# A change to a kernel

A Trainium2 kernel in raw Bass. Each change is traced through the code before it is run; then its result is given, and at the end why.

## The inputs

From the reference program:

~~~python
kernel_name = 'mk_conv_seq_d2_conv_nchw256_r2_6fe9de'
~~~

The reference program's inputs, by name, type and shape:

~~~text
x: float32 [8, 128, 32, 32]
L0_conv_norm_w: float32 [128]
L0_conv_norm_b: float32 [128]
L0_conv_wq: float32 [128, 128]
L0_conv_bq: float32 [128]
L0_conv_wk: float32 [128, 128]
L0_conv_bk: float32 [128]
L0_conv_wv: float32 [128, 128]
L0_conv_bv: float32 [128]
L0_conv_wp: float32 [128, 128]
L0_conv_bp: float32 [128]
L1_conv_w1: float32 [49, 32]
L1_conv_b1: float32 [32]
L1_conv_w2: float32 [32, 3]
L1_conv_b2: float32 [3]
L1_conv_wr: float32 [128, 128]
~~~

## The kernel

This version passes the check below. Parts that the changes do not touch are left out, as marked.

~~~python
from contextlib import ExitStack
import numpy as np
import concourse.bass as bass
from concourse import mybir
F32 = mybir.dt.float32
F32R = mybir.dt.float32r
ALU = mybir.AluOpType
ACT = mybir.ActivationFunctionType
AX = mybir.AxisListType
B, C, SIDE = 8, 128, 32
N = SIDE * SIDE
P = 128
HALF = 512
TILES = N // P
# ... lines 15 to 18 left out
NK = TAPS * TAPS
KEPS = 1e-8
NZ = 7
CH = 16 * NZ
NF = (NK + 1) // 2
UA = 2 * CH + 2 * NF
UB = 4 * NZ
UR = UA + TILES * UB
UW = TILES * UA + UB
HID = 32
PAIRS = (NK + 1) // 2
BATCHES = ((0, B - 2), (B - 2, B))
T_U1, T_U2, T_PR, T_EX, T_COS = 0, HALF, 2 * HALF, 2 * HALF + 2 * P, 2 * HALF + 2 * P + 2 * CH
T_END = T_COS + N
def shape_tables():
# ... lines 34 to 81 left out
    gam3 = np.zeros((NK, 2 * PAIRS * NK))
    gam3[:, :NK * NK] = np.stack([np.kron(o[a], o[b]).real for a, b in taps]).reshape(NK, -1)
    misc = np.zeros((P, M_END))
    c0 = 0
    misc[:, :P] = eye
    misc[:, P:2 * P] = np.kron(np.eye(GROUPS), np.full((C // GROUPS,) * 2, GROUPS / C))
    c0 = 2 * P
# ... lines 89 to 104 left out
    misc[:NK, c0] = misc[NK:2 * NK, c0 + 1] = 1
    f = np.float32
    return {"ana": ana.astype(f), "syn": syn.astype(f), "gam": gam.astype(f),
            "gam3": gam3.astype(f), "misc": misc.astype(f)}
# ... lines 109 to 119 left out
GAM = 2 * NZ * CH
def attention_filter_kernel(nc, x, norm_w, norm_b, wq, bq, wk, bk, wv, bv, wp, bp, w1, b1, w2, b2,
                            wr, ana, syn, gam, gam3, misc, out):
    x_v = x.rearrange("b c h w -> b c (h w)")
    out_v = out.rearrange("b c h w -> c b (h w)")
    with ExitStack() as ctx:
        def sb(name, shape, dt=F32):
            return ctx.enter_context(nc.sbuf_tensor(name, shape, dt))
        def sem(name):
            return ctx.enter_context(nc.semaphore(name))
        X = sb("X", [P, B * N])
        T = sb("T", [P, N])
# ... lines 132 to 135 left out
        E = sb("E", [P, 4 * N])
# ... lines 137 to 139 left out
        R = sb("R", [P, B * UR])
# ... lines 141 to 143 left out
        WRAW = E[:, 0:5 * P].rearrange("p (i c) -> p i c", i=5)
# ... lines 145 to 159 left out
        K = sb("K", [NK, 2 * B])
        G3S = sb("G3S", [2 * NK, P])
        PS = ctx.enter_context(nc.psum_tensor("PS", [P, 8 * HALF], F32))
        eye = MISC[:, M_EYE:M_EYE + P]
        avg = MISC[:, M_AVG:M_AVG + P]
        QI, KI, VI, RI_ = 0, 1, 2, 3
        def s_bank(t):
            return PS[:, (t % 2) * N:(t % 2 + 1) * N]
# ... lines 168 to 174 stand in the diff
        GH, GL = QH[:, 0:4 * CH], QL[:, 0:4 * CH]
        V3H, V3L = QH[:, 4 * CH:4 * CH + P], QL[:, 4 * CH:4 * CH + P]
        KBH, KBL = QH[:, 4 * CH + P:4 * CH + 2 * P], QL[:, 4 * CH + P:4 * CH + 2 * P]
        G0 = 4 * CH + 2 * P
        GCH, GCL = QH[0:CH, G0:G0 + B * 4 * NZ], QL[0:CH, G0:G0 + B * 4 * NZ]
        ZH, ZL = KH, KL
        GAMS, GAM3S = E[0:NK, 0:GAM], E[0:NK, GAM:GAM + 2 * PAIRS * NK]
        KHAT, ZF = SYN[:, 0:N], SYN[:, N:2 * N]
        G3C = SYN[0:2 * NK, 2 * N:2 * N + B * PAIRS]
        RST = T[:, 0:4 * CH]
# ... lines 185 to 202 stand in the diff
        block = ctx.enter_context(nc.Block())
        def passes(hi1, lo1, hi2, lo2):
            return ((hi1, hi2), (hi1, lo2), (lo1, hi2))
        def attention(run, eng):
            run(0, True, False, True)
            with eng.Fori(1, B - 1) as b:
                run(b, True, True, True)
# ... lines 210 to 223 stand in the diff
        def _(sp):
            sp.dma_start(X[:, 0:N], x_v[0]).then_inc(s["d_x0"], 16)
            sp.dma_start(MISC[:], misc).then_inc(s["d_misc"], 16)
            for i, w in enumerate((wq, wk, wv, wp, wr)):
                sp.dma_start(WRAW[:, i, :], w).then_inc(s["d_w"], 16)
            for b in range(1, B):
                sp.dma_start(X[:, b * N:(b + 1) * N], x_v[b]).then_inc(s["d_xs"], 16)
            sp.dma_start(SYN[:], syn).then_inc(s["d_syn"], 16)
# ... lines 232 to 238 stand in the diff
                    .then_inc(s["d_out"], 16)
            sp.wait_ge(s["d_out"], 16 * B)
        @block.tensor
        def _(pe):
            def mm(o, a, b_, start, stop):
                return pe.matmul(o, a, b_, start=start, stop=stop)
            pe.wait_ge(s["d_misc"], 16)
            pe.wait_ge(s["d_w"], 16 * 5)
            for slot, i in enumerate((0, 1, 3, 4)):
                ins = pe.transpose(bank(MISC_BANK)[:, slot * P:(slot + 1) * P], WRAW[:, i, :], eye)
            ins.then_inc(s["p_wt"], 1)
            pe.wait_ge(s["v_wpt"], 1)
            pe.wait_ge(s["d_vec"], 16 * 6)
            mm(bank(PV_BANK)[:, 0:P], WRAW[:, 2, :], WPT, True, True)
            mm(bank(PV_BANK)[:, P:P + 1], WPT, VEC[:, 4:5], True, True).then_inc(s["p_bvp"], 1)
            def group_norm(cols, n):
                lo, hi = cols
                pe.wait_ge(s["v_gn"], 6 * n + 1)
                mm(bank(PV_BANK)[:, 256:256 + hi - lo], avg, MV[:, lo:hi, 0], True, True)\
                    .then_inc(s["p_gn1"], 1)
                pe.wait_ge(s["v_gn"], 6 * n + 3)
                mm(bank(PV_BANK)[:, 288:288 + hi - lo], avg, GD[:, lo:hi], True, True)\
# ... lines 261 to 263 left out
            def project(w, bias_sem, base):
                for h in range(2):
                    o = PS[:, base + h * HALF:base + (h + 1) * HALF]
                    for n, (a, r) in enumerate(passes(WH[:, w, :], WL[:, w, :],
                                                      HNH[:, h * HALF:(h + 1) * HALF],
                                                      HNL[:, h * HALF:(h + 1) * HALF])):
                        ins = mm(o, a, r, n == 0, n == 2)
                    ins.then_inc(s[bias_sem], 1)
            def scores(b, t):
                q0 = slice(t * P, (t + 1) * P)
                for n, (a, r) in enumerate(passes(QH[:, q0], QL[:, q0], KH, KL)):
                    for h in range(2):
                        ins = mm(s_bank(t)[:, h * HALF:(h + 1) * HALF], a,
                                 r[:, h * HALF:(h + 1) * HALF], n == 0, n == 2)
                ins.then_inc(s["p_s"], 1)
            def transposes(b, t, after_first=True):
                pe.wait_ge(s["g_scl"], TILES * b + t + 1)
                for k in range(2):
                    if after_first:
                        pe.wait_ge(s["v_lo"], 2 * (TILES * b + t) + k - 1)
                    for j in range(4):
                        c0 = (t % 4) * N + (4 * k + j) * P
                        ins = pe.transpose(bank(ET_BANK + k)[:, j * P:(j + 1) * P],
                                           E[:, c0:c0 + P], eye)
                    ins.then_inc(s["p_tr"], 1)
            def values(b, h, c, first=False):
# ... lines 290 to 297 left out
                for j in (2 * c, 2 * c + 1):
                    e0 = (h * TILES + j) * HALF
                    for n, (a, r) in enumerate(passes(VH[:, j, :], VL[:, j, :],
                                                      ETH[:, e0:e0 + HALF], ETL[:, e0:e0 + HALF])):
                        ins = mm(bank(PV_BANK), a, r, j == 0 and n == 0, j == TILES - 1 and n == 2)
                if c == 3:
                    ins.then_inc(s["p_pv"], 1)
            def x1_transposes(p, h):
                pe.wait_ge(s["v_x1"], 2 * p + h + 1)
                for j in range(4):
                    c0 = h * HALF + j * P
                    ins = pe.transpose(bank(MISC_BANK)[:, j * P:(j + 1) * P], T[:, c0:c0 + P], eye)
                ins.then_inc(s["p_xt"], 1)
            def project_v(b, h):
                for j in range(4):
                    t0 = (4 * h + j) * P
                    for n, (a, r) in enumerate(passes(HNH[:, t0:t0 + P], HNL[:, t0:t0 + P],
                                                      WH[:, VI, :], WL[:, VI, :])):
                        ins = mm(bank(MISC_BANK)[:, j * P:(j + 1) * P], a, r, n == 0, n == 2)
                ins.then_inc(s["p_v"], 1)
            def analysis(p):
                pe.wait_ge(s["v_xl"], 2 * p + 2)
                pe.wait_ge(s["g_al"], 1)
                for t in range(TILES):
                    u = slice(t * UA, (t + 1) * UA)
                    for n, (a, r) in enumerate(passes(XTH[:, t, :], XTL[:, t, :],
                                                      ANH[:, u], ANL[:, u])):
                        mm(bank(MISC_BANK)[:, 0:UA], a, r, t == 0 and n == 0,
                           t == TILES - 1 and n == 2)
                u = slice(TILES * UA, UW)
                for t in range(TILES):
                    o = bank(MISC_BANK)[:, UA + t * UB:UA + (t + 1) * UB]
                    for n, (a, r) in enumerate(passes(XTH[:, t, :], XTL[:, t, :],
                                                      ANH[:, u], ANL[:, u])):
                        ins = mm(o, a, r, n == 0, n == 2)
                ins.then_inc(s["p_u"], 1)
            def rt(n, again):
                pe.wait_ge(s["g_rst"], 2 * n + 2)
                if again:
                    pe.wait_ge(s["v_rtl"], n)
                for i in range(4):
                    ins = pe.transpose(bank(4)[0:CH, i * P:(i + 1) * P],
                                       RST[:, i * CH:(i + 1) * CH], eye)
                ins.then_inc(s["p_rt"], 1)
            def r3(n, mixed=True):
                pe.wait_ge(s["v_rtl"], n + 1)
                if mixed:
                    pe.wait_ge(s["v_o"], 2 * n - 2)
                m = 0
                for c in range(2):
                    w = slice(T_PR + c * P, T_PR + (c + 1) * P)
                    d_ = slice((2 + c) * P, (3 + c) * P)
                    for a, r in passes(SYH[0:CH, w], SYL[0:CH, w], RTH[0:CH, d_], RTL[0:CH, d_]):
                        ins = mm(bank(5)[:, 0:P], a, r, m == 0, m == 5)
                        m += 1
                ins.then_inc(s["p_r3"], 1)
            def v3(n):
                pe.wait_ge(s["a_r3"], n + 1)
                pe.wait_ge(s["v_g3s"], n + 1)
                mm(bank(5)[:, P:2 * P], G3S[:], R3S, True, True).then_inc(s["p_v3"], 1)
            def vt(n):
                pe.wait_ge(s["v_v3l"], n + 1)
                pe.wait_ge(s["v_gh"], 2 * n + 2)
                for i in range(4):
                    d_ = slice(i * P, (i + 1) * P)
                    g = slice(i * CH, (i + 1) * CH)
                    jobs = list(passes(GH[0:CH, g], GL[0:CH, g], RTH[0:CH, d_], RTL[0:CH, d_]))
                    if i >= 2:
                        w = slice(T_EX + (i - 2) * CH, T_EX + (i - 1) * CH)
                        jobs += passes(SYH[0:NK, w], SYL[0:NK, w], V3H[0:NK, :], V3L[0:NK, :])
                    for m, (a, r) in enumerate(jobs):
                        ins = mm(bank(6)[0:CH, d_], a, r, m == 0, m == len(jobs) - 1)
                ins.then_inc(s["p_vt"], 1)
# ... lines 371 to 380 stand in the diff
                for m, (a, r) in enumerate(passes(KBH[0:NK, :], KBL[0:NK, :],
                                                  SYH[0:NK, w], SYL[0:NK, w])):
                    ins = mm(bank(2 + h), a, r, m == 0, m == 2)
                ins.then_inc(s["p_kh"], 1)
            def z(b, h):
# ... lines 386 to 388 left out
                for a, r in passes(VTH[0:CH, d_], VTL[0:CH, d_], SYH[0:CH, T_U2:T_U2 + HALF],
                                   SYL[0:CH, T_U2:T_U2 + HALF]):
# ... lines 391 to 393 left out
                for i in range(2):
                    d_ = slice(i * P, (i + 1) * P)
                    for a, r in passes(VTH[0:CH, d_], VTL[0:CH, d_], SYH[0:CH, w], SYL[0:CH, w]):
                        jobs.append((grid[:, :, 16 * i:16 * (i + 1)], a,
                                     r.rearrange("c (h w) -> c h w", w=16)))
                for m, (o, a, r) in enumerate(jobs):
                    ins = mm(o, a, r, m == 0, m == len(jobs) - 1)
# ... lines 401 to 411 stand in the diff
                pe.wait_ge(s["a_mag"], g + 1)
                for b in range(lo, hi):
                    ins = mm(small_bank[0:NF, b:b + 1], R[:, b * UR + 2 * CH + NF:b * UR + UA],
                             MISC[:, M_MEAN:M_MEAN + 1], True, True)
                ins.then_inc(s["p_c25"], 1)
            def hidden(g):
                lo, hi = BATCHES[g]
                pe.wait_ge(s["v_c25"], g + 1)
                mm(small_bank[0:HID, lo:hi], W1S[:], C25[:, lo:hi], True, True)\
                    .then_inc(s["p_hid"], 1)
            def parameters(g):
                lo, hi = BATCHES[g]
                pe.wait_ge(s["v_hid"], g + 1)
                for j in range(3):
                    ins = mm(small_bank[0:NK, 32 + j * B + lo:32 + j * B + hi], W2R[:, j, :],
                             HIDV[:, lo:hi], True, True)
                ins.then_inc(s["p_par"], 1)
            def kernel_sum(g):
                lo, hi = BATCHES[g]
                pe.wait_ge(s["a_ex"], g + 1)
                mm(small_bank[0:NK, 64 + lo:64 + hi], MISC[0:NK, M_ONES:M_ONES + NK],
                   ML[:, ML_K, lo:hi], True, True).then_inc(s["p_sum"], 1)
            def kernel_transposed(g):
                lo, hi = BATCHES[g]
# ... lines 436 to 457 stand in the diff
                if cur:
                    pe.wait_ge(s["g_hl"], b + 1)
                    if prev:
# ... lines 461 to 467 left out
                for t in range(TILES):
# ... lines 469 to 479 left out
                    if prev:
                        if t == 0 and not cur:
                            transposes(p, 6)
                            values(p, 0, 2)
                            pe.wait_ge(s["a_ur"], b)
# ... lines 485 to 487 left out
                        if t == 1:
# ... lines 489 to 492 left out
                            if drain:
                                kernel_transposed(0)
                        if t == 2:
                            values(p, 1, 0)
                            pe.wait_ge(s["a_ur"], b)
                            if last:
                                pe.wait_ge(s["v_hid"], 1)
                            if drain:
                                pe.wait_ge(s["v_k"], 2)
# ... lines 502 to 516 stand in the diff
                                pe.wait_ge(s["v_xl"], 2 * p + 1)
                            if last:
                                pe.wait_ge(s["v_par"], 3)
                            project_v(b, 0)
# ... lines 521 to 525 left out
                    if t == 6:
                        if prev:
                            if cur:
                                pe.wait_ge(s["v_vl"], 2 * b + 2)
                            else:
# ... lines 531 to 537 stand in the diff
                                pe.wait_ge(s["d_mlp"], 16 * 4)
                                mm(bank(PV_BANK)[0:NF, 320:320 + HID],
                                   MISC[0:NK, M_SEL:M_SEL + NF], W1[:], True, True)\
                                    .then_inc(s["p_w1s"], 1)
                                pe.wait_ge(s["v_w1s"], 1)
                            values(b, 0, 0, first=not prev)
                    if t == 7:
                        if prev:
                            analysis(p)
# ... lines 547 to 570 stand in the diff
                    pe.wait_ge(s["v_o"], 1)
                    kernel_sum(1)
# ... lines 573 to 593 stand in the diff
            for i, v in enumerate((norm_w, norm_b, bq, bk, bv, bp)):
                act.dma_start(VEC[:, i:i + 1], v.rearrange("(c a) -> c a", a=1))\
                    .then_inc(s["d_vec"], 16)
            act.dma_start(R[:, 0:UW], ana).then_inc(s["d_ana"], 16)
            act.dma_start(W1[:], w1).then_inc(s["d_mlp"], 16)
            act.dma_start(B1[:], b1.rearrange("(c a) -> c a", a=1)).then_inc(s["d_mlp"], 16)
            act.dma_start(W2[:], w2).then_inc(s["d_mlp"], 16)
            act.dma_start(B2[:], b2.rearrange("(a c) -> a c", a=1).broadcast_to([NK, 3]))\
                .then_inc(s["d_mlp"], 16)
# ... lines 603 to 608 left out
            act.wait_ge(s["d_ana"], 16)
            act.activation(ANH[:, 0:UA], R[:, 0:UA], ACT.Copy).then_inc(s["a_ur"], 1)
            act.activation(ANH[:, UA:UW], R[:, UA:UW], ACT.Copy).then_inc(s["a_ah"], 1)
            def project_hi(dst, base, bias, done, out_sem, b):
                for h in range(2):
                    act.wait_ge(s[done], 2 * b + h + 1)
                    act.activation(dst[:, h * HALF:(h + 1) * HALF],
                                   PS[:, base + h * HALF:base + (h + 1) * HALF], ACT.Identity,
# ... lines 617 to 634 left out
            def k_hi(n):
                act.wait_ge(s["v_k"], 1 if isinstance(n, int) and n < BATCHES[0][1] else 3)
                if is_later(n):
                    act.wait_ge(s["p_kh"], 2 * n)
                act.activation(KBH[0:NK, :], K[:, bass.ds(n, 1)].broadcast_to([NK, P]), ACT.Copy)\
                    .then_inc(s["a_kbh"], 1)
            def khat_copy(n, h):
                act.wait_ge(s["p_kh"], 2 * n + h + 1)
                if is_later(n):
                    act.wait_ge(s["g_kx"], 2 * n + h - 1)
                act.activation(KHAT[:, h * HALF:(h + 1) * HALF], bank(2 + h), ACT.Copy)\
                    .then_inc(s["a_kh2"], 1)
# ... lines 647 to 652 left out
            def rt_hi(n):
                copy(RTH[0:CH, :], bank(4, HALF, CH), "p_rt", n + 1, "a_rth")
            def r3_copy(n):
                copy(R3S, bank(5, P, 2 * NK), "p_r3", n + 1, "a_r3")
            def v3_hi(n):
                copy(V3H[0:NK, :], PS[0:NK, 5 * HALF + P:5 * HALF + 2 * P], "p_v3", n + 1, "a_v3h")
            def vt_hi(n):
                copy(VTH[0:CH, :], bank(6, HALF, CH), "p_vt", n + 1, "a_vth")
            def magnitudes(g):
                lo, hi = BATCHES[g]
                act.wait_ge(s["v_m2"], 2 * g + 2)
                act.activation(FR[:, lo:hi, NF:2 * NF], FR[:, lo:hi, 0:NF], ACT.Sqrt)\
                    .then_inc(s["a_mag"], 1)
            def lambda_1(g):
                lo, hi = BATCHES[g]
                act.wait_ge(s["v_par"], 3 * g + 3)
                act.activation(ML[:, ML_LAM, lo:hi], ML[:, ML_P2, lo:hi], ACT.Exp)\
                    .then_inc(s["a_lam"], 1)
            def unnormalised(g):
                lo, hi = BATCHES[g]
                act.wait_ge(s["v_ex"], g + 1)
# ... lines 674 to 680 stand in the diff
                p = b - 1
                last, drain = cur and not nxt, not cur
                if drain:
                    unnormalised(0)
                    act.wait_ge(s["g_one"], 3)
# ... lines 686 to 693 left out
                for t in range(TILES):
# ... lines 695 to 704 left out
                    if drain and t == 1:
                        act.wait_ge(s["d_syn"], 16)
                        act.wait_ge(s["p_pv"], 2 * p + 1)
                        act.activation(SYH, SYN[:], ACT.Copy).then_inc(s["a_sh"], 1)
# ... lines 709 to 718 left out
                            misc_hi(VH[:, 4:8, :], "p_v", 2 * b + 2, "a_vh")
                    if drain and t == 5:
                        rt_hi(0)
                    if prev:
# ... lines 723 to 740 stand in the diff
            def step(i, more):
                if more:
                    rt_hi(i + 1)
                if is_step(i, 1):
                    unnormalised(1)
                if more:
                    r3_copy(i + 1)
                z_hi(i, 0)
                if more:
                    v3_hi(i + 1)
                z_hi(i, 1)
                if more:
                    khat_copy(i + 1, 0)
                    khat_copy(i + 1, 1)
                if is_step(i, 0):
                    lambda_1(1)
                if more > 1:
# ... lines 758 to 765 stand in the diff
            TT, TS, STT = dve.tensor_tensor, dve.tensor_scalar, dve.scalar_tensor_tensor
            def stats(b):
                for h in range(2):
                    dve.bn_stats(STAT[:, b, 6 * h:6 * h + 6],
# ... lines 770 to 774 left out
            def gn_step(ins):
                gn[0] += 1
                ins.then_inc(s["v_gn"], 1)
# ... lines 778 to 781 left out
            def group_norm(cols, n):
# ... lines 783 to 789 left out
                gn_step(TT(GD[:, lo:hi], GS[:, lo:hi], MV[:, lo:hi, 1], ALU.add))
                dve.wait_ge(s["p_gn2"], n + 1)
                gn_step(TS(GS[:, lo:hi], gv, GN_EPS, None, ALU.add))
                dve.wait_ge(s["g_gn"], n + 1)
                gn_step(TS(GA[:, lo:hi], GD[:, lo:hi], VEC[:, 0:1], None, ALU.mult))
                TT(GS[:, lo:hi], GM[:, lo:hi], MV[:, lo:hi, 0], ALU.add).then_inc(s["v_bqs"], 1)
# ... lines 796 to 798 left out
                gn_step(TS(GB[:, lo:hi], GS[:, lo:hi], -1.0, VEC[:, 1:2], ALU.mult, ALU.add))
            dve.wait_ge(s["d_x0"], 16)
# ... lines 801 to 815 left out
            dve.wait_ge(s["d_vec"], 16 * 6)
            TT(BVP[:], bank(PV_BANK)[:, P:P + 1], VEC[:, 5:6], ALU.add).then_inc(s["v_bvp"], 1)
# ... lines 818 to 821 left out
            def hn(b):
                TS(T[:], X[:, bass.ds(b * N, N)], GA[:, bass.ds(b, 1)], GB[:, bass.ds(b, 1)],
                   ALU.mult, ALU.add).then_inc(s["v_t"], 1)
            hn(0)
            dve.wait_ge(s["v_bvp"], 1)
            def project_lo(dst, hi, base, bias, done, out_sem, b):
                for h in range(2):
                    d_ = slice(h * HALF, (h + 1) * HALF)
                    dve.wait_ge(s[done], 2 * b + h + 1)
                    STT(out=dst[:, d_], in0=PS[:, base + h * HALF:base + (h + 1) * HALF],
                        scalar=bias, in1=hi[:, d_].bitcast(F32), op0=ALU.add, op1=ALU.subtract)\
# ... lines 833 to 855 left out
            def residual(p, h):
                dve.wait_ge(s["p_pv"], 2 * p + h + 1)
                STT(out=T[:, h * HALF:(h + 1) * HALF], in0=bank(PV_BANK), scalar=BVP[:, 0:1],
                    in1=X[:, bass.ds(p * N + h * HALF, HALF)], op0=ALU.add, op1=ALU.add)\
# ... lines 860 to 863 left out
            def g3_copy(n):
                if is_later(n):
                    dve.wait_ge(s["p_v3"], n)
                TT(G3S[:, 0:2 * PAIRS].rearrange("p (c j) -> p c j", j=2),
                   G3C[:, bass.ds(n * PAIRS, PAIRS)].rearrange("p (c j) -> p c j", j=1)
                   .broadcast_to([2 * NK, PAIRS, 2]),
                   MISC[0:2 * NK, M_PAIR:M_PAIR + 2].rearrange("p (c j) -> p c j", c=1)
                   .broadcast_to([2 * NK, PAIRS, 2]), ALU.mult).then_inc(s["v_g3s"], 1)
            def k_lo(n):
                lo(KBL[0:NK, :], K[:, bass.ds(n, 1)].broadcast_to([NK, P]), KBH[0:NK, :],
                   "a_kbh", n + 1, "v_kbl")
            def g_full(n, dst, blocks):
                if is_later(n):
                    dve.wait_ge(s["p_vt"], n)
                gc = blocks[:, bass.ds(n * 4 * NZ, 4 * NZ)].bitcast(F32)
                TT(dst[0:CH, :].rearrange("p (c w q) -> p c w q", c=4, w=16),
                   gc.rearrange("p (c a q) -> p c a q", c=4, a=1).broadcast_to([CH, 4, 16, NZ]),
                   MISC[0:CH, M_MASK:M_MASK + 16].rearrange("p (c w q) -> p c w q", c=1, q=1)
                   .broadcast_to([CH, 4, 16, NZ]), ALU.mult).then_inc(s["v_gh"], 1)
            def rt_lo(n):
                lo(RTL[0:CH, :], bank(4, HALF, CH), RTH[0:CH, :], "a_rth", n + 1, "v_rtl")
            def v3_lo(n):
                lo(V3L[0:NK, :], PS[0:NK, 5 * HALF + P:5 * HALF + 2 * P], V3H[0:NK, :],
                   "a_v3h", n + 1, "v_v3l")
            def vt_lo(n):
                lo(VTL[0:CH, :], bank(6, HALF, CH), VTH[0:CH, :], "a_vth", n + 1, "v_vtl")
            def z_sum(b, h):
                d_ = slice(h * HALF, (h + 1) * HALF)
                dve.wait_ge(s["p_z"], 2 * b + h + 1)
                dve.wait_ge(s["g_kx"], 2 * b + h + 1)
                TT(ZF[:, d_], bank(h), ZF[:, d_], ALU.add).then_inc(s["v_z"], 1)
# ... lines 895 to 901 stand in the diff
                ml[0] += 1
                ins.then_inc(s["v_ml"], 1)
            def settle():
                dve.wait_ge(s["v_ml"], ml[0])
# ... lines 906 to 909 left out
            def squares(g):
                lo_, hi_ = BATCHES[g]
                dve.wait_ge(s["a_ur"], hi_ + 1)
                fr = FR[:, lo_:hi_]
                TT(fr, fr, fr, ALU.mult).then_inc(s["v_m2"], 1)
                dve.wait_ge(s["v_m2"], 2 * g + 1)
                TT(fr[:, :, 0:NF], fr[:, :, 0:NF], fr[:, :, NF:2 * NF], ALU.add)\
                    .then_inc(s["v_m2"], 1)
            def centre_mean(g):
                lo_, hi_ = BATCHES[g]
                dve.wait_ge(s["p_c25"], g + 1)
                dve.tensor_copy(C25[:, lo_:hi_], small_bank[0:NF, lo_:hi_]).then_inc(s["v_c25"], 1)
            def relu(g):
                lo_, hi_ = BATCHES[g]
                dve.wait_ge(s["p_hid"], g + 1)
                TS(HIDV[:, lo_:hi_], small_bank[0:HID, lo_:hi_], B1[:, 0:1], 0.0, ALU.add,
                   ALU.max).then_inc(s["v_hid"], 1)
            def params(g):
                g0[:] = BATCHES[g]
                dve.wait_ge(s["p_par"], g + 1)
                for j, row in enumerate((ML_P, ML_P + 1, ML_P2)):
                    TS(ML[:, row, g0[0]:g0[1]],
                       small_bank[0:NK, 32 + j * B + g0[0]:32 + j * B + g0[1]], B2[:, j:j + 1],
                       None, ALU.add).then_inc(s["v_par"], 1)
                dve.wait_ge(s["v_par"], 3 * g + 3)
            def direction(g):
# ... lines 936 to 949 left out
                small(TT(p1, p1, wide(ML_TINY, 2), ALU.add))
# ... lines 951 to 953 left out
                TT(m(ML_N2), m(ML_SQ), m(ML_SQ + 1), ALU.add).then_inc(s["v_n2"], 1)
# ... lines 955 to 958 left out
                small(TS(m(ML_SGN), m(ML_SGN), 2.0, -1.0, ALU.mult, ALU.add))
            def half_angle(g):
                g0[:] = BATCHES[g]
                dve.wait_ge(s["g_nr"], g + 1)
                small(TT(m(ML_M), m(ML_A + 1), m(ML_NR), ALU.add))
# ... lines 964 to 968 left out
                small(TT(m(ML_NN), m(ML_NN), m(ML_SQ), ALU.add))
                settle()
                small(TT(m(ML_SC, 2), m(ML_SC, 2), wide(ML_A, 2), ALU.add))
# ... lines 972 to 975 left out
            def exponent(g):
# ... lines 977 to 979 left out
                dve.wait_ge(s["a_lam"], g + 1)
                small(TS(m(ML_L2), m(ML_LAM), KEPS, None, ALU.add))
# ... lines 982 to 984 left out
                small(STT(out=m(ML_UV + 1), in0=m(ML_SC), scalar=y_, in1=m(ML_UV + 1),
                          op0=ALU.mult, op1=ALU.add))
# ... lines 987 to 997 left out
                TT(m(ML_E), m(ML_UV), m(ML_UV + 1), ALU.add).then_inc(s["v_ex"], 1)
            def normalised(g):
                lo_, hi_ = g0[:] = BATCHES[g]
                dve.wait_ge(s["p_sum"], g + 1)
                TS(ML[:, ML_RS, lo_:hi_], small_bank[0:NK, 64 + lo_:64 + hi_], KEPS, None, ALU.add)\
                    .then_inc(s["v_sum"], 1)
                dve.wait_ge(s["v_sum"], g + 1)
                small(dve.reciprocal(m(ML_RS), m(ML_RS)))
                settle()
                TT(K[:, lo_:hi_], ML[:, ML_K, lo_:hi_], ML[:, ML_RS, lo_:hi_], ALU.mult)\
                    .then_inc(s["v_k"], 1)
            def transposed(g):
                lo_, hi_ = BATCHES[g]
                dve.wait_ge(s["p_kt"], g + 1)
                dve.tensor_copy(K[:, B + lo_:B + hi_], small_bank[0:NK, 128 + lo_:128 + hi_])\
                    .then_inc(s["v_k"], 1)
            def g_blocks_lo(g, bk_):
                dve.wait_ge(s["a_gch"], g + 1)
                TT(g_by_image(GCL, g), g_columns(g, bk_), g_by_image(GCH, g).bitcast(F32),
                   ALU.subtract).then_inc(s["v_gcl"], 1)
                dve.wait_ge(s["v_gcl"], g + 1)
            def g3_columns(g, bk_):
# ... lines 1020 to 1027 stand in the diff
                p = b - 1
                last, drain = cur and not nxt, not cur
                if last:
                    squares(0)
# ... lines 1032 to 1034 left out
                for t in range(TILES):
                    if prev and t == 0:
                        et_lo(p, 6)
                    if drain and t == 0:
# ... lines 1039 to 1051 left out
                    if cur:
                        if not prev and t in (1, 2, 3, 4):
                            if t == 1:
                                dve.wait_ge(s["d_xs"], 16 * (B - 1))
# ... lines 1056 to 1059 left out
                        if nxt and t == TILES - 1:
                            if prev:
                                dve.wait_ge(s["g_x1"], 2 * p + 2)
# ... lines 1063 to 1071 left out
                    if drain and t == 3:
                        k_lo(0)
                    if prev:
                        if t == 1:
                            residual(p, 0)
                            if drain:
                                transposed(0)
                                dve.wait_ge(s["a_sh"], 1)
                                TT(SYL, SYN[:], SYH.bitcast(F32), ALU.subtract)\
                                    .then_inc(s["v_sl"], 1)
                        if t == 2:
                            misc_lo(XTL[:, 0:4, :], XTH[:, 0:4, :], "a_xh", 2 * p + 1, "v_xl")
                        if t == 5:
                            residual(p, 1)
                            if drain:
                                rt_lo(0)
                    if cur:
                        if t == 4:
                            misc_lo(VL[:, 0:4, :], VH[:, 0:4, :], "a_vh", 2 * b + 1, "v_vl")
                        if t == 5:
                            misc_lo(VL[:, 4:8, :], VH[:, 4:8, :], "a_vh", 2 * b + 2, "v_vl")
                            if not prev:
                                group_norm((1, B), 1)
                                dve.wait_ge(s["d_mlp"], 16 * 4)
# ... lines 1096 to 1099 left out
                                    .then_inc(s["v_w1s"], 1)
                    if prev and t == 6:
                        misc_lo(XTL[:, 4:8, :], XTH[:, 4:8, :], "a_xh", 2 * p + 2, "v_xl")
                        if drain:
# ... lines 1104 to 1115 stand in the diff
            def stats_later(i):
                for h in range(2):
                    dve.bn_stats(STAT[:, i, 6 * h:6 * h + 6],
                                 X[:, i * N + h * HALF:i * N + (h + 1) * HALF])\
# ... lines 1120 to 1124 left out
            def step(i, more):
                if is_step(i, 0):
                    centre_mean(1)
                if more:
                    rt_lo(i + 1)
                if is_step(i, 1):
                    exponent(1)
                z_sum(i, 0)
                if is_step(i, 0):
                    relu(1)
                if more:
                    g_full(i + 1, GH, GCH)
                z_sum(i, 1)
                if is_step(i, 0):
                    params(1)
                if is_step(i, 1):
                    normalised(1)
                if more:
                    v3_lo(i + 1)
                    g_full(i + 1, GL, GCL)
                if is_step(i, 0):
                    direction(1)
                if more:
                    vt_lo(i + 1)
                if is_step(i, 1):
                    transposed(1)
                result(i, 0)
                if more > 1:
                    g3_copy(i + 2)
                    k_lo(i + 2)
# ... lines 1155 to 1163 stand in the diff
            TT = pool.tensor_tensor
            pool.memset(GP[:], -0.5).then_inc(s["g_one"], 1)
            pool.memset(GP2[:], 0.5).then_inc(s["g_one"], 1)
            pool.memset(G3S[:], 0.0).then_inc(s["g_one"], 1)
            pool.wait_ge(s["g_one"], 1)
# ... lines 1169 to 1185 left out
            def keep_x1(p, h):
                pool.wait_ge(s["v_x1"], 2 * p + h + 1)
                pool.tensor_copy(X[:, bass.ds(p * N + h * HALF, HALF)],
                                 T[:, h * HALF:(h + 1) * HALF]).then_inc(s["g_x1"], 1)
            def rst(n):
                if is_later(n):
                    pool.wait_ge(s["p_rt"], n)
                else:
                    pool.wait_ge(s["p_xt"], 2 * B - 1)
                    pool.wait_ge(s["g_x1"], 2 * B - 1)
                pool.tensor_copy(RST[:, 0:2 * CH], R[:, bass.ds(n * UR, 2 * CH)])\
                    .then_inc(s["g_rst"], 1)
                pool.tensor_copy(RST[:, 2 * CH:4 * CH], R[:, bass.ds(n * UR + UA, 2 * CH)])\
                    .then_inc(s["g_rst"], 1)
            def root(g):
                lo, hi = BATCHES[g]
                pool.wait_ge(s["v_n2"], g + 1)
                TT(ML[:, ML_NR, lo:hi], ML[:, ML_N2, lo:hi],
                   GP2[0:NK, 0:1].broadcast_to([NK, hi - lo]), ALU.pow).then_inc(s["g_nr"], 1)
            def k_x1(n, h):
                d_ = slice(h * HALF, (h + 1) * HALF)
                pool.wait_ge(s["a_kh2"], 2 * n + h + 1)
                if is_later(n):
# ... lines 1209 to 1238 left out
            def step(i, more):
                if more > 1:
                    rst(i + 2)
                z_lo(i, 0)
                z_lo(i, 1)
                if more:
                    k_x1(i + 1, 0)
                    k_x1(i + 1, 1)
                if is_step(i, 0):
                    root(1)
# ... lines 1249 to 1267 left out
~~~

## The check

Each version is built for the chip and then run in the instruction-level simulator with its race detector on. The run must end, and the outputs must be finite and agree with the reference within bounds. A version can fail by a data race, a semaphore race, a deadlock, NaN or inf, wrong values, a read of memory that it has not written, or a refusal by the build. The simulator fills memory that was never written with NaN and refuses most reads of bytes that still belong to an earlier tile. The race detector takes semaphore waits and drains, with what follows from them, as order. Queue order serves between TensorE's matmuls and transposes, except in the row-tile case below; on another engine it does not order a compute instruction's write after an earlier compute instruction's read, whatever the distance. It also counts as data races, when nothing orders them, two engines on one PSUM bank and 32-partition quadrant, reads included; two matmuls from different row tiles of one tiling mode into one bank and quadrant; and two Pool instructions in which different Q7 cores both read or both write the same 16 partitions, the cores being counted from each operand's start partition. A wait on an engine's compute instruction covers its earlier compute instructions. Most reads of SBUF or PSUM bytes last written under another tensor's name are refused, padding included.

## Change 1, to the kernel above

~~~diff
--- before.py
+++ after.py
@@ -168,7 +168,6 @@
         def bank(i, n=HALF, parts=P):
             return PS[0:parts, i * HALF:i * HALF + n]
         ET_BANK, PV_BANK, MISC_BANK = 4, 6, 7
-        MIX_BANK = (7, 5)
         SYH, SYL = ETH[:, 0:T_END], ETL[:, 0:T_END]
         RTH, RTL = HNH[:, 0:4 * P], HNL[:, 0:4 * P]
         VTH, VTL = HNH[:, 4 * P:8 * P], HNL[:, 4 * P:8 * P]
@@ -185,18 +184,20 @@
         R3S = T[0:2 * NK, 4 * P:5 * P]
         FR = R[:, :].rearrange("p (b u) -> p b u", b=B)[:, :, 2 * CH:2 * CH + 2 * NF]
         small_bank = bank(MISC_BANK)
+        def g_bank(bk_, parts, c0, n):
+            return PS[0:parts, bk_ * HALF + c0 * B:bk_ * HALF + (c0 + n) * B]\
+                .rearrange("p (c b) -> p c b", b=B)
         def g_columns(g, bk_):
             lo, hi = BATCHES[g]
-            return bank(bk_)[0:CH, 0:2 * NZ * 2 * B]\
-                .rearrange("p (i g b) -> p b g i", g=2, b=B)[:, lo:hi]
+            return g_bank(bk_, CH, 0, 2 * NZ * 2).rearrange("p (i g) b -> p b g i", g=2)[:, lo:hi]
         def g_by_image(t, g):
             lo, hi = BATCHES[g]
             return t.rearrange("p (b g i) -> p b g i", b=B, g=2)[:, lo:hi]
-        names = """d_x0 d_xs d_w d_vec d_misc d_ana d_syn d_mlp d_gam d_out
+        names = """d_x0 d_xs d_w d_vec d_misc d_ana d_syn d_mlp d_gam d_gam3 d_out
             p_wt p_bvp p_w1s v_w1s a_root p_gn1 p_gn2 v_wt v_wpt v_wpv v_bvp v_bqs v_wl a_wh v_st v_gn g_gn a_ah g_al v_w2r
             v_t a_hh g_hl p_q a_qh v_ql p_k a_kh v_kl p_s v_mx a_exp v_ri g_scl p_tr a_hi v_lo
             p_pv v_x1 g_x1 p_xt a_xh v_xl p_v a_vh v_vl p_u a_ur
-            v_m2 a_mag p_c25 v_c25 p_hid v_hid p_par v_ml v_n2 g_nr a_lam v_ex a_ex p_sum v_par v_sum v_k p_kt p_g12 p_g3 a_gch v_gcl v_g3c g_one a_sh v_sl
+            v_m2 a_mag p_c25 v_c25 p_hid v_hid p_par v_ml v_n2 g_nr a_lam v_ex a_ex p_sum v_par v_sum v_k p_kt p_g3 a_gch v_gcl v_g3c g_one a_sh v_sl
             g_rst p_rt a_rth v_rtl p_r3 a_r3 v_g3s p_v3 a_v3h v_v3l v_gh p_vt a_vth v_vtl
             a_kbh v_kbl p_kh a_kh2 g_kx p_z v_z a_zh g_zl p_o v_o""".split()
         s = {n: sem(n) for n in names}
@@ -210,14 +211,16 @@
             run(B - 1, True, True, False)
             run(B, False, True, False)
         def synthesis(step, eng):
-            step(0, 3)
-            step(1, 3)
-            with eng.Fori(2, B - 3) as i:
+            for i in range(3):
+                step(i, 3)
+            with eng.Fori(3, B - 3) as i:
                 step(i, 3)
             for i in range(B - 3, B):
                 step(i, B - 1 - i)
         def is_step(i, n):
             return isinstance(i, int) and i == n
+        def mix_bank(b, h):
+            return 5 if h == 1 or is_step(b, 2) else 7
         def is_later(n):
             return not isinstance(n, int) or n > 0
         @block.sync
@@ -232,7 +235,7 @@
             sp.wait_ge(s["p_tr"], 2 * TILES * B - 4)
             sp.dma_start(GAMS, gam).then_inc(s["d_gam"], 16)
             sp.wait_ge(s["p_tr"], 2 * TILES * B)
-            sp.dma_start(GAM3S, gam3).then_inc(s["d_gam"], 16)
+            sp.dma_start(GAM3S, gam3).then_inc(s["d_gam3"], 16)
             with sp.Fori(0, B) as b:
                 sp.wait_ge(s["v_o"], 2 * b + 2)
                 sp.dma_start(out_v[:, bass.ds(b, 1), :], X[:, bass.ds(b * N, N)])\
@@ -371,10 +374,6 @@
             def khat(n, h, again):
                 if h == 0:
                     pe.wait_ge(s["v_kbl"], n + 1)
-                if h == 0 and not isinstance(n, int):
-                    pe.wait_ge(s["a_gch"], 2)
-                    pe.wait_ge(s["v_gcl"], 2)
-                    pe.wait_ge(s["v_g3c"], 2)
                 if again:
                     pe.wait_ge(s["a_kh2"], 2 * n + h - 1)
                 w = slice(T_COS + h * HALF, T_COS + (h + 1) * HALF)
@@ -401,11 +400,13 @@
                 ins.then_inc(s["p_z"], 1)
             def mix(b, h):
                 pe.wait_ge(s["g_zl"], 2 * b + h + 1)
-                if is_later(b):
+                if is_step(b, 2) and h == 1:
+                    pe.wait_ge(s["v_o"], 2 * b + 1)
+                elif is_later(b):
                     pe.wait_ge(s["v_o"], 2 * b + h - 1)
                 d_ = slice(h * HALF, (h + 1) * HALF)
                 for m, (a, r) in enumerate(passes(WH[:, RI_, :], WL[:, RI_, :], ZH[:, d_], ZL[:, d_])):
-                    ins = mm(bank(MIX_BANK[h]), a, r, m == 0, m == 2)
+                    ins = mm(bank(mix_bank(b, h)), a, r, m == 0, m == 2)
                 ins.then_inc(s["p_o"], 1)
             def mean_magnitudes(g):
                 lo, hi = BATCHES[g]
@@ -436,22 +437,26 @@
                 pe.wait_ge(s["v_k"], 2 * g + 1)
                 mm(small_bank[0:NK, 128 + lo:128 + hi], MISC[0:NK, M_TR:M_TR + NK], K[:, lo:hi],
                    True, True).then_inc(s["p_kt"], 1)
-            def borders_12(g, bk_):
+            def borders_12(g, bk_, piece):
+                if piece == 0:
+                    pe.wait_ge(s["v_k"], 2 * g + 2)
+                    pe.wait_ge(s["d_gam"], 16)
                 lo, hi = BATCHES[g]
-                pe.wait_ge(s["v_k"], 2 * g + 2)
-                pe.wait_ge(s["d_gam"], 32)
-                o = bank(bk_)[0:CH, 0:2 * NZ * 2 * B].rearrange("p (i g b) -> p i g b", g=2, b=B)
+                o = g_bank(bk_, CH, 0, 2 * NZ * 2).rearrange("p (i g) b -> p i g b", g=2)
                 k2 = K[:, :].rearrange("p (g b) -> p g b", g=2)
-                for i in range(2 * NZ):
+                for i in range(5 * piece, min(5 * piece + 5, 2 * NZ)):
                     ins = mm(o[:, i, :, lo:hi], GAMS[:, i * CH:(i + 1) * CH], k2[:, :, lo:hi],
                              True, True)
-                ins.then_inc(s["p_g12"], 1)
-            def borders_3(g, bk_):
+            def borders_3(g, bk_, piece):
+                if piece == 0:
+                    pe.wait_ge(s["d_gam3"], 16)
                 lo, hi = BATCHES[g]
-                for i in range(PAIRS):
-                    ins = mm(bank(bk_)[0:2 * NK, i * B + lo:i * B + hi],
-                             GAM3S[:, i * 2 * NK:(i + 1) * 2 * NK], K[:, lo:hi], True, True)
-                ins.then_inc(s["p_g3"], 1)
+                o = g_bank(bk_, 2 * NK, 4 * NZ, PAIRS)
+                for i in range(5 * piece, 5 * piece + 5):
+                    ins = mm(o[:, i, lo:hi], GAM3S[:, i * 2 * NK:(i + 1) * 2 * NK], K[:, lo:hi],
+                             True, True)
+                if piece == 4:
+                    ins.then_inc(s["p_g3"], 1)
             def image(b, cur, prev, nxt):
                 p = b - 1
                 last, drain = cur and not nxt, not cur
@@ -502,15 +507,22 @@
                             x1_transposes(p, 0)
                         if t == 3:
                             values(p, 1, 1)
+                            if drain:
+                                borders_12(0, 0, 0)
+                                borders_12(0, 0, 1)
                             if last:
                                 pe.wait_ge(s["v_xl"], 2 * p + 1)
                                 parameters(0)
                         if t == 4:
                             values(p, 1, 2)
+                            if drain:
+                                borders_12(0, 0, 2)
+                                borders_3(0, 0, 0)
                         if t == 5:
                             values(p, 1, 3)
                             if drain:
                                 rt(0, False)
+                                borders_3(0, 0, 1)
                     if cur:
                         if t == 4:
                             if prev:
@@ -531,7 +543,13 @@
                                 pe.wait_ge(s["v_xl"], 2 * p + 1)
                             x1_transposes(p, 1)
                             if drain:
-                                borders_12(0, 0)
+                                pe.wait_ge(s["v_sl"], 1)
+                                r3(0, False)
+                                borders_3(0, 0, 2)
+                                khat(0, 0, False)
+                                borders_3(0, 0, 3)
+                                khat(0, 1, False)
+                                borders_3(0, 0, 4)
                         if cur:
                             if not prev:
                                 pe.wait_ge(s["v_gn"], 12)
@@ -547,24 +565,25 @@
                         if cur:
                             values(b, 0, 1)
                         if drain:
-                            pe.wait_ge(s["v_sl"], 1)
-                            r3(0, False)
-                            khat(0, 0, False)
-                            borders_3(0, 1)
                             v3(0)
-                            khat(0, 1, False)
+                            pe.wait_ge(s["a_ur"], B + 1)
                             vt(0)
                             rt(1, True)
                             pe.wait_ge(s["a_ur"], B + 1)
                             mean_magnitudes(1)
             attention(image, pe)
             def step(i, more):
+                def piece(n):
+                    if is_step(i, 2):
+                        borders_3(1, 7, n)
                 z(i, 0)
+                piece(0)
                 if is_step(i, 0):
                     hidden(1)
                 if more:
                     r3(i + 1, is_later(i))
                 z(i, 1)
+                piece(1)
                 if is_step(i, 0):
                     parameters(1)
                 if is_step(i, 1):
@@ -573,21 +592,29 @@
                 if more:
                     v3(i + 1)
                     khat(i + 1, 0, True)
+                    piece(2)
                     khat(i + 1, 1, True)
+                    piece(3)
                     vt(i + 1)
                 if is_step(i, 0):
                     pe.wait_ge(s["v_par"], 6)
                 if is_step(i, 1):
                     kernel_transposed(1)
+                    rt(i + 2, True)
                     pe.wait_ge(s["v_k"], 4)
                 mix(i, 0)
                 mix(i, 1)
-                if more > 1:
+                piece(4)
+                if more > 1 and not is_step(i, 1):
                     rt(i + 2, True)
                 if is_step(i, 1):
-                    pe.wait_ge(s["a_kh2"], 2 * i + 4)
-                    borders_12(1, 2)
-                    borders_3(1, 3)
+                    pe.wait_ge(s["v_o"], 2 * i + 1)
+                    for n in range(3):
+                        borders_12(1, 7, n)
+                if is_step(i, 2):
+                    pe.wait_ge(s["a_gch"], 2)
+                    pe.wait_ge(s["v_gcl"], 2)
+                    pe.wait_ge(s["v_g3c"], 2)
             synthesis(step, pe)
         @block.scalar
         def _(act):
@@ -674,7 +701,7 @@
                 act.activation(ML[:, ML_K, lo:hi], ML[:, ML_E, lo:hi], ACT.Exp, scale=-1.0)\
                     .then_inc(s["a_ex"], 1)
             def g_blocks_hi(g, bk_):
-                act.wait_ge(s["p_g12"], g + 1)
+                act.wait_ge(s["p_g3"], g + 1)
                 act.activation(g_by_image(GCH, g), g_columns(g, bk_), ACT.Copy)\
                     .then_inc(s["a_gch"], 1)
             def image(b, cur, prev, nxt):
@@ -723,18 +750,18 @@
                         if t == 6:
                             misc_hi(XTH[:, 4:8, :], "p_xt", 2 * p + 2, "a_xh")
                             if drain:
+                                khat_copy(0, 0)
                                 g_blocks_hi(0, 0)
+                                khat_copy(0, 1)
+                                act.wait_ge(s["g_x1"], 2 * B)
+                                r3_copy(0)
                         if t == 7:
                             act.wait_ge(s["p_u"], p + 1)
                             act.activation(R[:, bass.ds(p * UR, UR)], bank(MISC_BANK, UR), ACT.Copy)\
                                 .then_inc(s["a_ur"], 1)
                             if drain:
-                                act.wait_ge(s["g_x1"], 2 * B)
-                                r3_copy(0)
+                                v3_hi(0)
                                 magnitudes(1)
-                                khat_copy(0, 0)
-                                v3_hi(0)
-                                khat_copy(0, 1)
                                 vt_hi(0)
                                 k_hi(1)
             attention(image, act)
@@ -758,8 +785,8 @@
                     k_hi(i + 2)
                 if more:
                     vt_hi(i + 1)
-                if is_step(i, 1):
-                    g_blocks_hi(1, 2)
+                if is_step(i, 2):
+                    g_blocks_hi(1, 7)
             synthesis(step, act)
         @block.vector
         def _(dve):
@@ -895,7 +922,7 @@
             def result(b, h):
                 dve.wait_ge(s["p_o"], 2 * b + h + 1)
                 xs = X[:, bass.ds(b * N + h * HALF, HALF)]
-                TT(xs, bank(MIX_BANK[h]), xs, ALU.add).then_inc(s["v_o"], 1)
+                TT(xs, bank(mix_bank(b, h)), xs, ALU.add).then_inc(s["v_o"], 1)
             g0 = [0, 0]
             ml = [0]
             def small(ins):
@@ -1020,8 +1047,8 @@
                 lo_, hi_ = BATCHES[g]
                 dve.wait_ge(s["p_g3"], g + 1)
                 dve.tensor_copy(G3C.rearrange("p (b c) -> p b c", b=B)[:, lo_:hi_, :],
-                                bank(bk_)[0:2 * NK, 0:PAIRS * B]
-                                .rearrange("p (c b) -> p b c", b=B)[:, lo_:hi_, :])\
+                                g_bank(bk_, 2 * NK, 4 * NZ, PAIRS)
+                                .rearrange("p c b -> p b c")[:, lo_:hi_, :])\
                     .then_inc(s["v_g3c"], 1)
                 dve.wait_ge(s["v_g3c"], g + 1)
             def image(b, cur, prev, nxt):
@@ -1104,12 +1131,12 @@
                             g_blocks_lo(0, 0)
                             g_full(0, GH, GCH)
                             g_full(0, GL, GCL)
+                            dve.wait_ge(s["v_sl"], 1)
+                            g3_columns(0, 0)
+                            g3_copy(0)
                     if drain and t == 7:
+                        v3_lo(0)
                         squares(1)
-                        dve.wait_ge(s["v_sl"], 1)
-                        g3_columns(0, 1)
-                        g3_copy(0)
-                        v3_lo(0)
                         g3_copy(1)
                         vt_lo(0)
                         k_lo(1)
@@ -1155,9 +1182,9 @@
                 if is_step(i, 0):
                     half_angle(1)
                 result(i, 1)
-                if is_step(i, 1):
-                    g_blocks_lo(1, 2)
-                    g3_columns(1, 3)
+                if is_step(i, 2):
+                    g_blocks_lo(1, 7)
+                    g3_columns(1, 7)
             synthesis(step, dve)
         @block.gpsimd
         def _(pool):
~~~

### Trace

1. The hunks in order:
- `MIX_BANK` is removed. `g_bank` is added: `(c b)` columns of one PSUM bank, first block at `c0*B`.
- `d_gam3` is added and `p_g12` removed.
- `synthesis` unrolls steps 0..2, and the loop covers 3..4. `mix_bank` gives bank 5 for both halves of image 2, otherwise 7 and 5.
- SP: `gam3` now signals `d_gam3`.
- `khat`: the three waits for group 1 are removed. `mix` gets a special wait at b=2, h=1.
- `borders_12`/`borders_3` run in pieces. In the drain they use bank 0 from t=3 on, with `r3(0)`, `khat(0,*)` moved to t=6.
- PE steps: group 1's borders are in bank 7 across steps 1 and 2, and `rt(3)` moves ahead of `mix(1,0)`.
- ACT: `g_blocks_hi` waits `p_g3`, copies are reordered, and group 1 moves to step 2, bank 7.
- DVE: `result` uses `mix_bank`, `g3_columns` moves to t=6, and group 1 moves to step 2.

2. Do the piece counts cover everything? `borders_3` runs 5 pieces of 5, so `PAIRS` must be 25. `PAIRS=(NK+1)//2` and `NK=TAPS*TAPS`, with `TAPS` left out. The name `C25` with NF rows suggests NF=(NK+1)//2=25, so NK=49 and TAPS=7; NZ=7 fits too. Then 14 first-kind blocks split as 0–4, 5–9, 10–13, and `borders_3` covers 0–24. `GAM`=2·7·112=1568 and GAM3S ends at 1568+2450=4018, inside E's 4096.

3. Does one bank hold both results? First kind: 28·8=224 columns. Second: `c0=28`, 224 to (28+25)·8=424, below 512. They are disjoint. Every border matmul has start and stop true, so clearing the bank's written-bits harms no sum; the Trainium skill on PSUM says the clear touches bits, not data. The open `values` group lives in bank 6, a different bank. The reads `[:, lo:hi]` on b match the columns written for lo:hi.

4. Is the gam data present? GAMS covers E 0..1568, slots 0 and 1. `sp.wait_ge(s["p_tr"], 2 * TILES * B - 4)` is 124, i.e. tiles 0..5 of the last image transposed, so slots 0 and 1 are free. GAM3S waits 128. PE piece 0 of `borders_12` waits `d_gam` 16, and `borders_3` piece 0 waits `d_gam3` 16. Could PE at drain t=4 wait for a DMA that needs a later PE transpose? `x1_transposes(p,0)` at t=2 needs `residual(p,0)`, which needs `p_pv` 2p+1, hence `values(p,0,3)`, hence tiles 6 and 7 transposed. So `p_tr` 128 precedes t=4. No cycle.

5. Is bank 0 free at drain t=3? Its last user is the score of tile 6 of image 7 (banks 0,1). PE has passed `g_scl` for tile 6 in `transposes(p,6)`; the scaled exponent implies the bank was read. K: `v_k` 2 is waited at t=2 and again in piece 0. Closed.

6. Drain t=6 on PE: `v_sl`, `r3(0)`, pieces 2..4, `khat(0,0)`, `khat(0,1)`, with `p_g3`=1 last. `r3(0)` writes bank 5, previously the transposed tiles. `v_rtl` 1 comes from DVE at t=5, after the `et_lo` that fed `values(p,1,3)` for `residual(p,1)`. ACT's reads are before `a_rth`. Ordered. SYH/SYL overlay ETH/ETL; ACT writes SYH after `p_pv` 2p+1, and T_END=2528 lies inside the h=0 part (4096).

7. Does the new ACT order deadlock? ACT: `khat_copy(0,0)` (`p_kh` 1), `g_blocks_hi` (`p_g3` 1), `khat_copy(0,1)` (`p_kh` 2), `g_x1` 16, `r3_copy`. PE needs `v_kbl` 1 for `khat(0,0)`: DVE's `k_lo(0)` is at t=3, before `residual(p,1)`, and ACT's t=6 `misc_hi` needs that residual, so `k_hi(0)` must be earlier on ACT. PE reaches `p_g3` without anything from ACT's t=6 tail. DVE t=6: `g_blocks_lo` waits `a_gch` 1, then `g3_columns`. No cycle.

8. Is KHAT written while SYN is read? KHAT is SYN[:,0:N]. `khat_copy` waits `p_kh`, which follows PE's wait on `v_sl`, which follows DVE's SYN read, which waited `a_sh`. Both readers are covered, ACT's own included. G3C writes on DVE follow `v_sl` 1 likewise.

9. R3S is T 512..640. `r3_copy(0)` follows `misc_hi` with `p_xt` 2B and `g_x1` 2B, so PE and Pool have finished with that half. G3S: `g3_copy(0)` follows `a_gch`, and ACT passed `g_one` 3 earlier in the drain, so the memset is ordered.

10. Drain t=7: PE `analysis`, `v3(0)` (`a_r3` 1, `v_g3s` 1), `a_ur` B+1=9, `vt(0)` (`v_v3l`, `v_gh` 2), `rt(1)`, `mean_magnitudes(1)`. ACT: R copy, `v3_hi`, `magnitudes(1)`, `vt_hi`, `k_hi(1)`. DVE: `v3_lo`, `squares(1)`, `g3_copy(1)` (`p_v3` 1), `vt_lo`, `k_lo(1)`. `a_ur` reaches 9 (1 from ANH plus 8) before `v3_hi`; `magnitudes` waits `v_m2` 4 from squares, which needs only `a_ur` 9. It drains.

11. Bank 0 is next written by `z(0,0)`, whose waits are left out. `vt(0)` stands before it on PE and waits `v_v3l` 1; DVE's `v3_lo` comes after `g3_columns` with its own wait, and `a_gch` precedes. All readers of bank 0 are ordered ahead.

12. Step 1 on PE: ..., `vt(2)`, `kernel_transposed(1)`, `rt(3)`, `v_k` 4, `mix(1,0)` to bank 7, `mix(1,1)` to 5, `v_o` 3, then `borders_12(1,7,*)`. `v_o` 3 is `result(1,0)`, bank 7's reader. `rt(3)` needs `g_rst` 8 and `v_rtl` 3: Pool's `rst(3)` opens its step 1 (`p_rt` 3 from step 0), and DVE's `rt_lo(2)` opens its step 1. RTH is overwritten only after `p_rt` 4, which is still after `vt(2)`. No cycle, no overwrite.

13. Step 2: pieces 0..4 of `borders_3(1,7)` lie between z, khat and mix; bank 7 has no other user, since `mix_bank(2,*)` is 5. `mix(2,0)` in bank 5 waits for `v_o` only up to 3: does it hit `result(1,1)`, which is `v_o` 4? `r3(3)` earlier waited `v_o` 2·3−2=4. Does it hit R3/V3 readers? `vt(3)` before it waited `v_v3l` 4. `mix(2,1)` waits `v_o` 5, exactly `result(2,0)`. `r3(4)` waits 6. Closed.

14. Readers of bank 7: ACT waits `p_g3` 2, DVE `g_blocks_lo` waits `a_gch` 2, `g3_columns` follows it on DVE; never two engines together. `mix(3,0)` returns to bank 7 only after PE waits `a_gch`, `v_gcl`, `v_g3c` of 2. ACT and DVE reach those reads: `k_hi(4)` needs `p_kh` 8 from `khat(3,1)`, and `result(2,1)` needs `mix(2,1)`. No circle.

15. Is the removed `khat` guard still needed? It protected banks 2 and 3 from group 1's borders; no border uses them now. Is group 1 ready when used? `g3_copy(6)` is in step 4 and `g_full(6)` in step 5; the writes end in DVE's step 2 with waits on itself. Loop trips 3 and 4, then 5, 6, 7 with more=2,1,0, are the same for every engine. `rt` runs once per image: 3 in step 1, 4 in step 2, 5 and 6 in the loop, 7 in step 5.

16. E must keep GAM3S through step 2; no printed synthesis line writes E, though some lines are left out. The riskiest new access is `mix(2,0)` into bank 5, closed by `r3(3)`'s `v_o` 4 and `vt(3)`'s `v_v3l`; next is `mix(3,0)` into bank 7, closed by the waits at the end of step 2. No fault was found, so the forecast is a pass.

Verdict before the run: it passes the check (chance of passing: 87 in 100).

### Result

The version passed the check.

## Why change 1 passed

A near version failed with a semaphore race:

~~~text
SemaphoreRace: PE (I-1058) waits for semaphore $108 d_gam >= 16, which can be met by SP (I-68) (incremented it to 16) and also by SP (I-70) (incremented it to 32): on hardware the wait may pass after either.
~~~

From that version to this one:

~~~diff
--- before.py
+++ after.py
@@ -194,5 +194,5 @@
             lo, hi = BATCHES[g]
             return t.rearrange("p (b g i) -> p b g i", b=B, g=2)[:, lo:hi]
-        names = """d_x0 d_xs d_w d_vec d_misc d_ana d_syn d_mlp d_gam d_out
+        names = """d_x0 d_xs d_w d_vec d_misc d_ana d_syn d_mlp d_gam d_gam3 d_out
             p_wt p_bvp p_w1s v_w1s a_root p_gn1 p_gn2 v_wt v_wpt v_wpv v_bvp v_bqs v_wl a_wh v_st v_gn g_gn a_ah g_al v_w2r
             v_t a_hh g_hl p_q a_qh v_ql p_k a_kh v_kl p_s v_mx a_exp v_ri g_scl p_tr a_hi v_lo
@@ -236,5 +236,5 @@
             sp.dma_start(GAMS, gam).then_inc(s["d_gam"], 16)
             sp.wait_ge(s["p_tr"], 2 * TILES * B)
-            sp.dma_start(GAM3S, gam3).then_inc(s["d_gam"], 16)
+            sp.dma_start(GAM3S, gam3).then_inc(s["d_gam3"], 16)
             with sp.Fori(0, B) as b:
                 sp.wait_ge(s["v_o"], 2 * b + 2)
@@ -450,5 +450,5 @@
             def borders_3(g, bk_, piece):
                 if piece == 0:
-                    pe.wait_ge(s["d_gam"], 32)
+                    pe.wait_ge(s["d_gam3"], 16)
                 lo, hi = BATCHES[g]
                 o = g_bank(bk_, 2 * NK, 4 * NZ, PAIRS)
~~~

The riskiest place is the split of the border work into two waits. The kernel before the change took both loads on one count: `pe.wait_ge(s["d_gam"], 32)`, which only both DMAs together can reach. The new pieces want `GAMS` early, so `borders_12` waits for 16 alone.

In the near version `gam` and `gam3` both raised `d_gam`. SP issues the second after `sp.wait_ge(s["p_tr"], 2 * TILES * B)`, with no wait on `d_gam` between. The message names PE (I-1058) waiting for `d_gam >= 16`, met by SP (I-68) to 16 and by SP (I-70) to 32. I-1058 is likely piece 0 of `borders_12(0, 0, 0)`; the message does not name the source line.

The rule behind the message: a wait for at least a count races with an increment that it did not count when that increment is ordered neither after the wait nor after the increments that it counted, and the wait can also be met by it in their place. The DMA page in the Trainium skill gives the chip's reason: increments of a later DMA sharing the semaphore can fill the count before the earlier data has all landed. Wrong numbers on a chip were not run.

Now `.then_inc(s["d_gam3"], 16)` and `pe.wait_ge(s["d_gam3"], 16)` leave one DMA per semaphore, so 16 means that load alone.

The trace in hindsight. The forecast was right. Step 4 comes nearest: it quotes the separate `d_gam` and `d_gam3` waits and checks slots and a cycle, but never asks whether a shared count could meet the 16, the risk the near version showed. Steps 12 to 14 close the other main risks, banks 5 and 7, by counts that recount correctly. Step 2 infers `TAPS` = 7, and steps 11 and 16 rest partly on left-out lines (waits of `z`, other writers of `E`); the pass settles these doubts for the simulator only.

To carry over. When one wait for the total of two DMAs is split into an earlier wait for the first alone, check that the DMAs no longer share a semaphore, or that the second is issued only after the first's count has been waited for.
